# A change to a kernel

A Trainium2 kernel in Tile for eight cores. Each change is traced through the code before it is run; then its result is given, and at the end why.

## The inputs

From the reference program:

~~~python
kernel_name = 'mk_seq_preln_d1_jaxref_r8_7a6895'
_drawn_inputs = setup_float32
def setup_float32(seed: int=0):
    np.random.seed(seed)
    _w = jnp.asarray
    def _L0_attn_setup():
        import jax, jax.numpy as jnp
        import numpy as np
        HEAD_SIZE = 64
        key = jax.random.key(0)
        ks = jax.random.split(key, 5)
        B, N, D, H, E, O = (2, 256, 128, 16, HEAD_SIZE, 128)
        return {'query': jax.random.normal(ks[0], (B, N, D), dtype=jnp.float32), 'Wq': jax.random.normal(ks[1], (H, D, E), dtype=jnp.float32) / np.sqrt(D), 'Wk': jax.random.normal(ks[2], (H, D, E), dtype=jnp.float32) / np.sqrt(D), 'Wv': jax.random.normal(ks[3], (H, D, E), dtype=jnp.float32) / np.sqrt(D), 'Wp': jax.random.normal(ks[4], (H * E, O), dtype=jnp.float32) / np.sqrt(H * E), 'bp': jnp.zeros((O,), dtype=jnp.float32)}
    _L0_attn_in = _L0_attn_setup()
    def _L0_ffn_setup():
        import jax, jax.numpy as jnp
        import numpy as np
        EPS = 1e-06
        N_EXPERTS = 8
        def _rms_norm(x, scale, eps=EPS):
            mean_sq = jnp.mean(x.astype(jnp.float32) ** 2, axis=-1, keepdims=True)
            s = scale.astype(jnp.float32) * jax.lax.rsqrt(mean_sq + eps)
            return x * s.astype(x.dtype)
        def _dist2(x, y):
            nx = jnp.sum(x ** 2, axis=-1)[..., :, None]
            ny = jnp.sum(y ** 2, axis=-1)[..., None, :]
            return nx + ny - 2.0 * (x @ y.T)
        key = jax.random.key(0)
        ks = jax.random.split(key, 5)
        dim, hidden, E = (128, 256, N_EXPERTS)
        x = jax.random.normal(ks[0], (4, 256, dim), dtype=jnp.float32)
        scale = jnp.ones((dim,), dtype=jnp.float32)
        centroids = jax.random.normal(ks[1], (E, dim), dtype=jnp.float32)
        up_w = jax.random.normal(ks[2], (E, dim, hidden * 2), dtype=jnp.float32) * dim ** (-0.5)
        down_w = jax.random.normal(ks[3], (E, hidden, dim), dtype=jnp.float32) * hidden ** (-0.5)
        return {'x': x, 'scale': scale, 'centroids': centroids, 'up_w': up_w, 'down_w': down_w}
    _L0_ffn_in = _L0_ffn_setup()
    _d = {'L0_attn_query': _L0_attn_in['query'], 'L0_attn_Wq': _L0_attn_in['Wq'], 'L0_attn_Wk': _L0_attn_in['Wk'], 'L0_attn_Wv': _L0_attn_in['Wv'], 'L0_attn_Wp': _L0_attn_in['Wp'], 'L0_attn_bp': _L0_attn_in['bp'], 'L0_ffn_scale': _L0_ffn_in['scale'], 'L0_ffn_centroids': _L0_ffn_in['centroids'], 'L0_ffn_up_w': _L0_ffn_in['up_w'], 'L0_ffn_down_w': _L0_ffn_in['down_w']}
    _x0 = _d['L0_attn_query']
    _d['L0_attn_query'] = jax.random.normal(jax.random.fold_in(jax.random.key(0), 1), (8, 512, 128), dtype=_x0.dtype)
    del _x0
    return _d
def setup_float32(seed=0):
    import zlib
    import numpy as np
    out = dict(_drawn_inputs(seed))
    spreads = {'L0_attn_bp': (0.0, 0.1), 'L0_ffn_scale': (1.0, 0.2)}
    factors = {}
    for name, (base, spread) in spreads.items():
        noise = np.random.default_rng([zlib.crc32(name.encode()), seed]).standard_normal(out[name].shape)
        drawn = base * np.exp(spread * noise) if base else spread * noise
        out[name] = jnp.asarray(drawn.astype(out[name].dtype))
    for name, factor in factors.items():
        out[name] = (out[name] * factor).astype(out[name].dtype)
    return out
def setup_inputs():
    return {k: jnp.asarray(v).astype(jnp.bfloat16) for k, v in setup_float32(0).items()}
~~~

## The kernel

This version passes the check below.

~~~python
import concourse.bass as bass
import concourse.tile as tile
from concourse import mybir
from concourse.masks import make_identity
from concourse.kernels.custom_comms.mesh import tile_mesh_allgather_device
F32 = mybir.dt.float32
BF16 = mybir.dt.bfloat16
I32 = mybir.dt.int32
U32 = mybir.dt.uint32
ALU = mybir.AluOpType
ACT = mybir.ActivationFunctionType
AX = mybir.AxisListType
PSUM = bass.MemoryType.PSUM
N, D, H, E, NE, HID = 512, 128, 16, 64, 8, 256
NC = N // 128
GATHERS = ((0, 1), (2,), (3,))
ETYPE = mybir.EngineType
KRMS = (1.0 + 1e-6) ** -0.5
def input_shard_spec():
    return {"L0_attn_query": (("core_a", "core_b", "hbm"), None, None)}
def kernel(tc, ins, outs):
    nc = tc.nc
    out = outs[0]
    with (
        tc.tile_pool(name="const", bufs=1) as cp,
        tc.tile_pool(name="work", bufs=2) as wp,
        tc.tile_pool(name="ps_s", bufs=2, space=PSUM) as ps_s,
        tc.tile_pool(name="ps_o", bufs=1, space=PSUM) as ps_o,
        tc.tile_pool(name="ps_m", bufs=3, space=PSUM) as ps_m,
    ):
        x_sb = cp.tile([128, NC, D], BF16, name="x_sb")
        wq = cp.tile([128, H, E], BF16, name="wq")
        wk = cp.tile([128, H, E], BF16, name="wk")
        wv = cp.tile([128, H, E], BF16, name="wv")
        wpj = cp.tile([128, 8, 128], BF16, name="wpj")
        bp = cp.tile([128, 128], BF16, name="bp")
        scl = cp.tile([128, 1], BF16, name="scl")
        cen = cp.tile([NE, 128], BF16, name="cen")
        upw = cp.tile([128, NE, 2 * HID], BF16, name="upw")
        dnw = cp.tile([128, 2, NE, 128], BF16, name="dnw")
        nc.sync.dma_start(out=x_sb[:], in_=ins["L0_attn_query"][0].rearrange("(p c) d -> p c d", c=NC))
        nc.scalar.dma_start(out=wq[:], in_=ins["L0_attn_Wq"].rearrange("h d e -> d h e"))
        nc.sync.dma_start(out=wk[:], in_=ins["L0_attn_Wk"].rearrange("h d e -> d h e"))
        nc.sync.dma_start(out=wv[:], in_=ins["L0_attn_Wv"].rearrange("h d e -> d h e"))
        nc.sync.dma_start(out=bp[:], in_=ins["L0_attn_bp"][:].unsqueeze(0).to_broadcast([128, 128]))
        nc.sync.dma_start(out=scl[:], in_=ins["L0_ffn_scale"][:].unsqueeze(1))
        nc.sync.dma_start(out=cen[:], in_=ins["L0_ffn_centroids"][:, :])
        wp_v = ins["L0_attn_Wp"].rearrange("(e c hl) o -> hl e c o", e=E, hl=2)
        for hl in range(2):
            nc.sync.dma_start(out=wpj[hl * 64:(hl + 1) * 64], in_=wp_v[hl])
        nc.sync.dma_start(out=upw[:], in_=ins["L0_ffn_up_w"].rearrange("e d h -> d e h"))
        for k in range(2):
            nc.sync.dma_start(out=dnw[:, k],
                              in_=ins["L0_ffn_down_w"][:, k * 128:(k + 1) * 128, :].rearrange("e p d -> p e d"))
        zer = cp.tile([128, 512], BF16, name="zer")
        nc.gpsimd.memset(zer[:], 0.0)
        ident = cp.tile([128, 128], BF16, name="ident")
        make_identity(nc, ident[:])
        eps5 = cp.tile([128, 1], F32, name="eps5")
        nc.gpsimd.memset(eps5[:], 1e-5)
        scr = cp.tile([128, 1], F32, name="scr")
        mhalf = cp.tile([128, 8], F32, name="mhalf")
        nc.gpsimd.memset(mhalf[:], -0.5)
        vv = cp.tile([128, NC, H, E + 1], BF16, name="vv")
        identf = cp.tile([128, 128], F32, name="identf")
        iota8 = cp.tile([128, 8], U32, name="iota8")
        ones_f = cp.tile([128, 128], F32, name="ones_f")
        xb = cp.tile([128, NC, D], F32, name="xb")
        def warm(n):
            pw = ps_m.tile([128, 512], F32, name="m")
            for _ in range(n):
                nc.tensor.matmul(pw[:], zer[:, 0:128], zer[:], start=True, stop=True)
        mv = cp.tile([128, NC, 2], F32, name="mv")
        rstd = cp.tile([128, NC], F32, name="rstd")
        ve = cp.tile([128, NC], F32, name="ve")
        xn = cp.tile([128, NC, D], BF16, name="xn")
        xnT = cp.tile([128, N], BF16, name="xnT")
        def ln1():
            warm(12)
            pt = ps_m.tile([128, N], BF16, name="m")
            nc.scalar.activation(scr[:], eps5[:], ACT.Sqrt)
            sts = [wp.tile([128, 6], F32, name=f"st{c}", bufs=1) for c in range(NC)]
            for c in range(NC):
                nc.vector.bn_stats(sts[c][:], x_sb[:, c, :])
                if c:
                    nc.vector.bn_aggr(mv[:, c - 1, :], sts[c - 1][:])
            nc.vector.bn_aggr(mv[:, 3, :], sts[3][:])
            nc.scalar.activation(ve[:], mv[:, :, 1], ACT.Sqrt, bias=eps5[:])
            nc.scalar.activation(scr[:], ve[:, 0:1], ACT.Exp, scale=0.0)
            nc.vector.reciprocal(rstd[:], ve[:])
            for c in range(NC):
                nc.vector.tensor_scalar(xn[:, c, :], x_sb[:, c, :], mv[:, c, 0:1], rstd[:, c:c + 1],
                                        ALU.subtract, ALU.mult)
                nc.tensor.transpose(pt[:, c * 128:(c + 1) * 128], xn[:, c, :], ident[:])
            nc.vector.tensor_copy(xnT[:], pt[:])
            warm(2)
        def pool_consts():
            nc.gpsimd.memset(vv[:, :, :, E:E + 1], 1.0)
            make_identity(nc, identf[:])
            nc.gpsimd.iota(iota8[:], pattern=[[1, 8]], base=0, channel_multiplier=0)
            nc.gpsimd.memset(ones_f[:], 1.0)
            for c in range(NC):
                nc.gpsimd.tensor_tensor(xb[:, c, :], x_sb[:, c, :], bp[:], ALU.add)
        qT = cp.tile([128, 8, N], BF16, name="qT")
        kT = cp.tile([128, 8, N], BF16, name="kT")
        def qproj(p):
            pq = ps_m.tile([128, 512], F32, name="m")
            nc.tensor.matmul(pq[:], wq[:, 2 * p:2 * p + 2, :].rearrange("p h e -> p (h e)"), xnT[:],
                             start=True, stop=True)
            nc.vector.tensor_copy(qT[:, p, :], pq[:])
        def kproj(p):
            pk = ps_m.tile([128, 512], F32, name="m")
            nc.tensor.matmul(pk[:], wk[:, 2 * p:2 * p + 2, :].rearrange("p h e -> p (h e)"), xnT[:],
                             start=True, stop=True)
            nc.scalar.copy(kT[:, p, :], pk[:])
        def vproj(g, c):
            wvf = wv[:].rearrange("p h e -> p (h e)")
            pv = ps_m.tile([128, 512], F32, name="m")
            nc.tensor.matmul(pv[:], xnT[:, c * 128:(c + 1) * 128], wvf[:, g * 512:(g + 1) * 512],
                             start=True, stop=True)
            nc.vector.tensor_copy(vv[:, c, g * 8:(g + 1) * 8, 0:E], pv[:].rearrange("p (h e) -> p h e", e=E))
        sclf = cp.tile([128, 1], F32, name="sclf")
        cT = cp.tile([128, NE], F32, name="cT")
        rows = cp.tile([128, 2, NE], F32, name="rows")
        def router_consts():
            cenf = cp.tile([NE, 128], F32, name="cenf")
            nc.vector.tensor_copy(cenf[:], cen[:])
            nc.vector.tensor_scalar(sclf[:], scl[:], KRMS, None, ALU.mult)
            pc = ps_m.tile([128, 512], F32, name="m")
            nc.tensor.transpose(pc[:, 0:NE], cenf[:], identf[0:NE, 0:NE])
            cc = cp.tile([128, 2, NE], F32, name="cc")
            nc.vector.tensor_scalar(cT[:], pc[:, 0:NE], sclf[:], -2.0, ALU.mult, ALU.mult)
            nc.vector.tensor_copy(cc[:, 0, :], cT[:])
            nc.vector.tensor_copy(cc[:, 1, :], pc[:, 0:NE])
            nc.vector.tensor_tensor(cc[:, 1, :], cc[:, 1, :], cc[:, 1, :], ALU.mult)
            yield
            pc2 = ps_m.tile([128, 512], F32, name="m")
            nc.tensor.matmul(pc2[:, 0:2 * NE], ones_f[:], cc[:].rearrange("p a e -> p (a e)"), start=True, stop=True)
            nc.vector.tensor_copy(rows[:].rearrange("p a e -> p (a e)"), pc2[:, 0:2 * NE])
        def scores(c, p):
            pp = wp.tile([128, 2, 4, 128], BF16, name="pp", bufs=4)
            s = ps_s.tile([128, 2, 4, 128], F32, name="s")
            for m in range(4):
                for hl in range(2):
                    r = slice(hl * 64, hl * 64 + 64)
                    nc.tensor.matmul(s[:, hl, m, :], kT[r, p, m * 128:(m + 1) * 128],
                                     qT[r, p, c * 128:(c + 1) * 128], start=True, stop=True)
            nc.scalar.activation(pp[:], s[:], ACT.Exp, scale=0.125)
            return pp
        def av(p, pp, o):
            for hl in range(2):
                for m in range(4):
                    nc.tensor.matmul(o[:, hl, :], pp[:, hl, m, :], vv[:, m, 2 * p + hl, :],
                                     start=(m == 0), stop=(m == 3))
        rcs = cp.tile([128, NC * H // 2, 2], F32, name="rcs")
        def ffn(ci, oT, mine, tail):
            px = ps_m.tile([128, 512], F32, name="m")
            for k in range(8):
                nc.tensor.matmul(px[:, 0:128], oT[:, k, :], wpj[:, k, :], start=(k == 0), stop=(k == 7))
            x1 = wp.tile([128, 128], F32, name="x1")
            x1T = wp.tile([128, 128], F32, name="x1T")
            st = wp.tile([128, 6], F32, name="st")
            mv2 = wp.tile([128, 2], F32, name="mv2")
            ve2 = wp.tile([128, 1], F32, name="ve2")
            ve3 = wp.tile([128, 1], F32, name="ve3")
            ra = wp.tile([128, 1], F32, name="ra")
            rb = wp.tile([128, 1], F32, name="rb")
            nc.vector.tensor_tensor(x1[:], px[:, 0:128], xb[:, ci, :], ALU.add)
            ph = ps_m.tile([128, 512], F32, name="m")
            nc.vector.bn_stats(st[:], x1[:])
            nc.vector.bn_aggr(mv2[:], st[:])
            nc.vector.tensor_scalar(ve2[:], mv2[:, 1:2], 1e-11 / (1.0 + 1e-6), None, ALU.add)
            nc.vector.tensor_scalar(ve3[:], mv2[:, 1:2], 1e-5, None, ALU.add)
            nc.gpsimd.tensor_tensor(ra[:], ve2[:], mhalf[:, 0:1], ALU.pow)
            nc.gpsimd.tensor_tensor(rb[:], ve3[:], mhalf[:, 0:1], ALU.pow)
            xs = wp.tile([128, 128], F32, name="xs")
            nc.gpsimd.tensor_scalar(xs[:], x1[:], mv2[:, 0:1], rb[:], ALU.subtract, ALU.mult)
            sk = wp.tile([128, 128], F32, name="sk")
            nc.gpsimd.tensor_tensor(sk[:], x1[:], xs[:], ALU.add)
            yield "A"
            nc.tensor.transpose(ph[:, 0:128], x1[:], identf[:])
            nc.scalar.copy(x1T[:], ph[:, 0:128])
            yield "B"
            pr = ps_m.tile([128, 512], F32, name="m")
            nc.tensor.matmul(pr[:, 0:NE], x1T[:], cT[:], start=True, stop=True)
            xhb = wp.tile([128, 128], BF16, name="xhb")
            nc.vector.tensor_scalar(xhb[:], x1[:], mv2[:, 0:1], ra[:], ALU.subtract, ALU.mult)
            su = wp.tile([128, 8], F32, name="su")
            nc.vector.scalar_tensor_tensor(su[:], rows[:, 0, :], mv2[:, 0:1], pr[:, 0:NE], ALU.mult, ALU.subtract)
            sc = wp.tile([128, 8], F32, name="sc")
            nc.vector.scalar_tensor_tensor(sc[:], su[:], ra[:], rows[:, 1, :], ALU.mult, ALU.subtract)
            mx = wp.tile([128, 8], F32, name="mx")
            nc.vector.max(mx[:], sc[:])
            ix = wp.tile([128, 8], U32, name="ix")
            nc.vector.max_index(ix[:], mx[:], sc[:])
            oh = wp.tile([128, 8], F32, name="oh")
            nc.vector.tensor_tensor(oh[:], iota8[:], ix[:, 0:1].to_broadcast([128, 8]), ALU.is_equal)
            xg = wp.tile([128, NE, 128], BF16, name="xg")
            if tail:
                for e in range(NE):
                    if e % 3 == 2:
                        nc.scalar.activation(xg[:, e, :], xhb[:], ACT.Copy, scale=oh[:, e:e + 1])
                    else:
                        nc.vector.tensor_scalar(xg[:, e, :], xhb[:], oh[:, e:e + 1], None, ALU.mult)
            else:
                nc.gpsimd.tensor_tensor(xg[:], xhb[:].unsqueeze(1).to_broadcast([128, NE, 128]),
                                        oh[:].unsqueeze(2).to_broadcast([128, NE, 128]), ALU.mult)
            yield "C"
            yield "w"
            yield "w"
            xm = wp.tile([128, NE, 128], BF16, name="xm")
            pm = ps_m.tile([128, NE, 128], BF16, name="m")
            for e in range(NE):
                nc.tensor.transpose(pm[:, e, :], xg[:, e, :], ident[:])
            nc.vector.tensor_scalar(xm[:, 0:5, :], pm[:, 0:5, :], sclf[:], None, ALU.mult)
            nc.scalar.activation(xm[:, 5:8, :], pm[:, 5:8, :], ACT.Copy, scale=sclf[:])
            yield "D"
            hh = wp.tile([128, 2, 128], BF16, name="hh")
            pus = []
            def up(j):
                pu = ps_m.tile([128, 2, 128], F32, name="m")
                pus.append(pu)
                for ag in (1, 0):
                    for e in range(NE):
                        nc.tensor.matmul(pu[:, ag, :], upw[:, e, ag * 256 + j * 128:ag * 256 + j * 128 + 128],
                                         xm[:, e, :], start=(e == 0), stop=(e == NE - 1))
            def silu(j):
                pu = pus[j]
                tg = wp.tile([128, 128], BF16, name="tg")
                nc.scalar.activation(tg[:], pu[:, 1, :], ACT.Tanh, scale=0.5)
                hg = wp.tile([128, 128], BF16, name="hg")
                nc.vector.scalar_tensor_tensor(hg[:], tg[:], 1.0, pu[:, 1, :], ALU.add, ALU.mult)
                nc.vector.scalar_tensor_tensor(hh[:, j, :], hg[:], 0.5, pu[:, 0, :], ALU.mult, ALU.mult)
            for j in range(2):
                up(j)
                yield f"U{j}"
                silu(j)
                yield f"L{j}"
            z = wp.tile([128, NE, 128], BF16, name="z")
            pys = [ps_m.tile([128, 4, 128], F32, name="m") for _ in range(2)]
            for j in range(2):
                for g in range(2):
                    nc.tensor.matmul(pys[g][:], hh[:, j, :], dnw[:, j, g * 4:(g + 1) * 4, :],
                                     start=(j == 0), stop=(j == 1))
            nc.vector.tensor_tensor(z[:, 0:4, :], pys[0][:], oh[:, 0:4].unsqueeze(2).to_broadcast([128, 4, 128]),
                                    ALU.mult)
            for e in range(4, 8):
                nc.scalar.activation(z[:, e, :], pys[1][:, e - 4, :], ACT.Copy, scale=oh[:, e:e + 1])
            yield "W"
            pz = ps_m.tile([128, 512], F32, name="m")
            for e in range(NE):
                nc.tensor.matmul(pz[:, 0:128], ident[:], z[:, e, :], start=(e == 0), stop=(e == NE - 1))
            nc.vector.tensor_tensor(mine, pz[:, 0:128], sk[:], ALU.add)
            yield "Z"
        out_v = out.rearrange("b (p c) d -> p b c d", c=NC)
        ons = [cp.tile([128, H, E], BF16, name=f"on{c}") for c in range(NC)]
        oTs = [cp.tile([128, 8, 128], BF16, name=f"oT{c}") for c in range(NC)]
        mines, everys = [], []
        for g, cs in enumerate(GATHERS):
            mines.append(cp.tile([128, len(cs), 128], BF16, name=f"mine{g}"))
            everys.append(cp.tile([128, 8, len(cs) * 128], BF16, name=f"every{g}"))
        def finish_chunk(c):
            gi = [c in cs for cs in GATHERS].index(True)
            cs = GATHERS[gi]
            yield from ffn(c, oTs[c], mines[gi][:, cs.index(c), :], c == NC - 1)
            if c == cs[-1]:
                tile_mesh_allgather_device(tc, everys[gi][:], mines[gi][:].rearrange("p c d -> p (c d)"),
                                           "R p f -> S p R f", replica_groups=[list(range(8))])
                nc.sync.dma_start(out=out_v[:, :, cs[0]:cs[-1] + 1, :],
                                  in_=everys[gi][:].rearrange("p r (c d) -> p r c d", d=128))
            yield "G"
        def transposes(c, half):
            po = ps_m.tile([128, 4, 128], BF16, name="m")
            for k in range(4):
                p = half * 4 + k
                nc.tensor.transpose(po[:, k, :], ons[c][:, 2 * p:2 * p + 2, :].rearrange("p h e -> p (h e)"), ident[:])
            nc.vector.tensor_copy(oTs[c][:, half * 4:half * 4 + 4, :], po[:])
        def normalise(c, p, o):
            rc = rcs[:, c * 8 + p, :]
            nc.vector.reciprocal(rc.unsqueeze(2), o[:, :, E:E + 1])
            nc.vector.tensor_tensor(ons[c][:, 2 * p:2 * p + 2, :], o[:, :, 0:E],
                                    rc.unsqueeze(2).to_broadcast([128, 2, E]), ALU.mult)
        order = [(0, 0), (1, 0), (0, 1), (0, 2), (1, 1), (0, 3), (1, 2), (1, 3)]
        order += [(c, g) for c in (2, 3) for g in range(4)]
        units = [(c, 2 * g + k) for c, g in order for k in range(2)]
        fill = [(lambda f=f, p=p: f(p)) for p in (2, 3, 4, 5) for f in (qproj, kproj)]
        fill += [(lambda c=c: vproj(1, c)) for c in range(NC)]
        fill += [(lambda f=f, p=p: f(p)) for p in (6, 7) for f in (qproj, kproj)]
        with tc.manual_schedule(engines={ETYPE.PE, ETYPE.Activation, ETYPE.DVE}):
            ln1()
            pool_consts()
            qproj(0)
            kproj(0)
            qproj(1)
            pps = {0: scores(0, 0)}
            kproj(1)
            for c in range(3):
                vproj(0, c)
            pps[1] = scores(0, 1)
            vproj(0, 3)
            bg = []
            rcg = router_consts()
            pend = []
            def step():
                for c in list(bg):
                    label = next(tails[c], None)
                    if label in ("U0", "U1"):
                        next(tails[c])
                    if label == "G" or (c == 2 and label == "D"):
                        bg.remove(c)
            oring = ps_o.tile([128, 3, 2, E + 1], F32, name="o")
            tails = {c: finish_chunk(c) for c in range(NC)}
            def to(c, label):
                while next(tails[c]) != label:
                    pass
            for i, (c, p) in enumerate(units):
                if i + 2 < len(units):
                    pps[i + 2] = scores(*units[i + 2])
                if fill:
                    fill.pop(0)()
                while pend:
                    pend.pop(0)()
                if i % 2 == 0:
                    step()
                o = oring[:, i % 3]
                av(p, pps.pop(i), o)
                normalise(c, p, o)
                if i % 2 == 1:
                    step()
                if fill:
                    fill.pop(0)()
                if i in (8, 9):
                    next(rcg, None)
                if p % 4 == 3:
                    pend.append(lambda c=c, p=p: transposes(c, p // 4))
                if p == 7:
                    pend.append(lambda c=c: bg.append(c))
            while pend:
                pend.pop(0)()
            assert bg == [3]
            to(3, "A")
            to(2, "U0")
            to(3, "C")
            to(2, "U1")
            to(3, "D")
            to(2, "W")
            to(3, "U0")
            to(3, "L0")
            to(2, "Z")
            to(3, "L1")
            to(2, "G")
            to(3, "G")
~~~

## The check

Each version is built for the chip and then run in the instruction-level simulator with its race detector on. The run must end, and the outputs must be finite and agree with the reference within bounds. A version can fail by a data race, a semaphore race, a deadlock, NaN or inf, wrong values, a read of memory that it has not written, or a refusal by the build. The simulator fills memory that was never written with NaN and refuses most reads of bytes that still belong to an earlier tile. Tile gives a tile its slot at its first write; tiles of one tag take their slots in the order in which the code first writes them, while other ready work may be reordered; a deadlock over slots is found when the kernel is built. The race detector takes semaphore waits and drains, with what follows from them, as order. Queue order serves between TensorE's matmuls and transposes, except in the row-tile case below; on another engine it does not order a compute instruction's write after an earlier compute instruction's read, whatever the distance. It also counts as data races, when nothing orders them, two engines on one PSUM bank and 32-partition quadrant, reads included; two matmuls from different row tiles of one tiling mode into one bank and quadrant; and two Pool instructions in which different Q7 cores both read or both write the same 16 partitions, the cores being counted from each operand's start partition. A wait on an engine's compute instruction covers its earlier compute instructions. Most reads of SBUF or PSUM bytes last written under another tensor's name are refused, padding included.

## Change 1, to the kernel above

~~~diff
--- before.py
+++ after.py
@@ -25,7 +25,7 @@
         tc.tile_pool(name="const", bufs=1) as cp,
         tc.tile_pool(name="work", bufs=2) as wp,
         tc.tile_pool(name="ps_s", bufs=2, space=PSUM) as ps_s,
-        tc.tile_pool(name="ps_o", bufs=1, space=PSUM) as ps_o,
+        tc.tile_pool(name="ps_o", bufs=3, space=PSUM) as ps_o,
         tc.tile_pool(name="ps_m", bufs=3, space=PSUM) as ps_m,
     ):
         x_sb = cp.tile([128, NC, D], BF16, name="x_sb")
@@ -308,7 +308,6 @@
                         next(tails[c])
                     if label == "G" or (c == 2 and label == "D"):
                         bg.remove(c)
-            oring = ps_o.tile([128, 3, 2, E + 1], F32, name="o")
             tails = {c: finish_chunk(c) for c in range(NC)}
             def to(c, label):
                 while next(tails[c]) != label:
@@ -322,7 +321,7 @@
                     pend.pop(0)()
                 if i % 2 == 0:
                     step()
-                o = oring[:, i % 3]
+                o = ps_o.tile([128, 2, E + 1], F32, name="o")
                 av(p, pps.pop(i), o)
                 normalise(c, p, o)
                 if i % 2 == 1:
~~~

### Trace

1. The hunks in order.
   - Hunk 1: pool `ps_o`, in PSUM, goes from `bufs=1` to `bufs=3`.
   - Hunk 2: removes `oring = ps_o.tile([128, 3, 2, E + 1], F32, name="o")`, the single tile allocated before the unit loop.
   - Hunk 3: `o = oring[:, i % 3]` becomes `o = ps_o.tile([128, 2, E + 1], F32, name="o")`, a fresh tile per trip, 64 trips of tag `o` over three slots if every unit runs. No hand-written semaphore is touched.

2. The trip count. `order` has 8 entries for chunks 0 and 1 plus 8 for chunks 2 and 3, so 16, and `units` doubles that to 32. The 64 in step 1 is wrong: there are 32 tiles of tag `o`. Trip 0 is unit (0, 0), trip 15 is (1, 7) and trip 31 is (3, 7).

3. Shape of the new operand. E is 64, so `[128, 2, 65]` F32 is 130 words, 520 bytes per partition, within one 2 KiB bank. `av` writes `o[:, hl, :]`, 65 columns, and `normalise` reads `o[:, :, E:E + 1]` and `o[:, :, 0:E]`. The old view `oring[:, i % 3]` had this same `[128, 2, 65]` shape, so all three uses index legally. VectorE takes only one PSUM input in each: `rc` lies in `rcs`, which is in SBUF.

4. Are the bytes read written first under this tile? For hl 0 and 1, `start=(m == 0), stop=(m == 3)` covers all 65 columns of both halves before `normalise`. Could the second group's start harm the first, as both share a bank? Group hl=0 ends at m=3 before hl=1 begins, and clearing the bits leaves data in place. The values hold.

5. Slot reuse across trips. Trip 3 would take the slot of trip 0; its first matmul has to wait for trip 0's release, which follows the two VectorE reads in `normalise(c, p, o)`. Those are issued in trip 0 and depend on nothing from trip 3, so no cycle over slots forms. In trip 31 the slot comes from trip 28 on the same terms.

6. The old ring had three regions of one bank, so TensorE writing one region while VectorE read another was same-bank access that Tile had to serialize. The evident aim is to give each region its own bank. Does PSUM have the banks for that? The Trainium skill's PSUM page gives 8 banks of 2 KiB per partition, 16 KiB in all. The sum has to be formed exactly.

7. Bank sum, with each PSUM tile padded to a bank.
   - `ps_s`, `bufs=2`, tag `s`: `[128, 2, 4, 128]` F32 is 1024 words, 4096 bytes, 2 banks per slot, so 4 banks (8192 bytes).
   - `ps_m`, `bufs=3`, tag `m`: the largest is `[128, 512]` F32, 2048 bytes; `pm` at `[128, NE, 128]` BF16 is also 2048, and `pys` at `[128, 4, 128]` F32 is 2048. One bank per slot, 3 banks (6144 bytes).
   - `ps_o` before: `[128, 3, 2, 65]` F32 is 1560 bytes, padded to 2048, times 1, so 1 bank.
   - Before the change: 4 + 3 + 1 = 8 banks, 16384 bytes, exactly full.
   - `ps_o` after: 520 bytes padded to 2048, times 3, so 3 banks (6144 bytes).
   - After the change: 4 + 3 + 3 = 10 banks, 20480 bytes against 16384.

8. Could the three slots share a bank, since 3 × 520 = 1560 bytes would fit? PSUM slots are padded to one bank, and two live tiles never share one, so packing is excluded. Could the pools overlap in lifetime? All three are opened in the same `with (...)` statement and stay open to the kernel's end, so none gives its banks back to another. Could `ps_m` or `ps_s` be smaller than counted? The diff changes neither `bufs` nor any tile of theirs, and `warm`'s `[128, 512]` F32 alone fixes tag `m` at a bank.

9. Remaining place: is `oring` still named anywhere? The only read was the line replaced in hunk 3, so no dangling name precedes the allocation.

10. Weighing. Steps 3 to 5 and 9 show sound dataflow, but step 7 needs 10 PSUM banks where 8 exist, on every schedule and before any instruction runs. The forecast is that the build refuses the kernel for lack of PSUM space.

Verdict before the run: the build refuses it (chance of passing: 2 in 100).

### Result

The version was refused by the build.

~~~text
ValueError: Not enough space for pool "ps_m" with 6 kb per partition, max_allocated=0 in MemoryType.PSUM. There was 1 banks left
Pool allocated at kernel.py:35
~~~

## Trying a fix

Step 7 found it: `ps_s` takes 4 banks and `ps_o` now 3, so the message's 1 bank is left for `ps_m`, whose 6 kb need 3. Two banks must come free; one slot fewer of tag `s` gives exactly those, keeping the three `o` slots.

~~~diff
--- before.py
+++ after.py
@@ -25,5 +25,5 @@
         tc.tile_pool(name="const", bufs=1) as cp,
         tc.tile_pool(name="work", bufs=2) as wp,
-        tc.tile_pool(name="ps_s", bufs=2, space=PSUM) as ps_s,
+        tc.tile_pool(name="ps_s", bufs=1, space=PSUM) as ps_s,
         tc.tile_pool(name="ps_o", bufs=3, space=PSUM) as ps_o,
         tc.tile_pool(name="ps_m", bufs=3, space=PSUM) as ps_m,
~~~

The pools now need 2 + 3 + 3 = 8 banks, exactly the 8 present. The new risk is a cycle over the single `s` slot. Each `scores` call ends with the Exp that releases it, before the next call's matmuls, and at most three `pp` tiles of four slots are live then. Both accumulator and score slots are released by earlier code, so passing is very likely. Chance of passing: 94 in 100.

The patched version passed the check.

The run confirms that 2 + 3 + 3 = 8 banks fit and that the single `s` slot causes no deadlock here; the patched version was not run on a chip. The patch cures the fault and keeps all three hunks of the change. It gives up an overlap: with one `s` slot, the next unit's score matmuls must wait for the previous unit's Exp.

## Why change 1 failed

The deciding rule is that a PSUM pool takes its slots times their size, each slot rounded up to a whole bank, and that pools open together must fit side by side. The rounding is Tile's; the limit comes from the Trainium skill's PSUM page. The pool that a refusal names is the one that no longer fits, not always the one that grew. Before the change, keeping all three regions inside one tile protected these lines: they paid for one bank together.

On a chip. The build refuses this version, so no program exists and nothing reaches a chip.

The trace in hindsight. Step 7 decided it, and its sums recount correctly.

Step 1 is false in "64 trips of tag `o` over three slots if every unit runs"; `units` has 32 entries, as step 2 corrects on the spot.

The doubt of step 8, whether three 520-byte slots might share a bank, is settled by the refusal: packed into one bank they would have left 3 banks free, and 3 is what the remaining pool needs.

The slot order argued in step 5 was not tested by the refused build. The patched version keeps the three `o` slots and passed, so that order holds there.

To carry over. When a change raises `bufs` on a PSUM pool or splits one tile into several slots, round each slot up to a whole 2 KiB bank and add all pools open together against 8, above all where the passing kernel already uses all 8.
